# A change to a kernel

A Trainium2 kernel in raw Bass. Each change is traced through the code before it is run; then its result is given, and at the end why.

## The inputs

From the reference program:

~~~python
kernel_name = 'mk_gnn_preln_d4_gnn_r32_810f37'
~~~

The reference program's inputs, by name, type and shape:

~~~text
x: float32 [3125, 16]
src: int32 [103125]
dst: int32 [103125]
edge_attr_16: float32 [103125, 16]
L0_gnn_W1: float32 [16, 64]
L0_gnn_b1: float32 [64]
L0_gnn_W2: float32 [64, 64]
L0_gnn_b2: float32 [64]
L0_gnn_W3: float32 [64, 16]
L0_gnn_b3: float32 [16]
L1_gnn_pre_w1: float32 [16, 256]
L1_gnn_pre_b1: float32 [256]
L1_gnn_pre_w2: float32 [256, 256]
L1_gnn_pre_b2: float32 [256]
L1_gnn_conv_w: float32 [256, 256]
L1_gnn_conv_b: float32 [256]
L1_gnn_post_w1: float32 [512, 256]
L1_gnn_post_b1: float32 [256]
L1_gnn_post_w2: float32 [256, 16]
L1_gnn_post_b2: float32 [16]
L3_gnn_W_msg: float32 [16, 256]
L3_gnn_b_msg: float32 [256]
L3_gnn_W_attn: float32 [16, 256]
L3_gnn_b_attn: float32 [256]
~~~

## The kernel

This version passes the check below. Parts that the changes do not touch are left out, as marked.

~~~python
from contextlib import ExitStack
import concourse.bass as bass
from concourse import mybir
F32 = mybir.dt.float32
BF16 = mybir.dt.bfloat16
I32 = mybir.dt.int32
ALU = mybir.AluOpType
ACT = mybir.ActivationFunctionType
X = mybir.AxisListType.X
P = 128
NODES = 3125
EDGES = 103125
F = 16
TILES = -(-NODES // P)
# ... lines 15 to 28 left out
PAIR_TILES = -(-TURNS * BODY // P)
# ... lines 30 to 32 left out
BANKS = 8
CHUNKS = 7
CW = COLS // CHUNKS
SLOTS = 4
GSTEPS = -(-(EPAD + (SLOTS - 1) * (NODES + 1)) // (SLOTS * P))
GTOTAL = GSTEPS * P
BG = 5
BLK = BG * SLOTS
BLOCKS = GSTEPS // BG
TURN = 4
TURNS_IN_CHUNK = 4
CH = F * F
ROW = 3 * CH
# ... lines 46 to 51 left out
assert EPAD % GROUP == 0 and COLS % CHUNKS == 0 and GSTEPS % BG == 0 and BLOCKS % 2 == 0
# ... lines 53 to 56 left out
        self.eng, self.sem, self.n = eng, sem, 0
    def add(self, ins):
        ins.then_inc(self.sem, 1)
        self.n += 1
    def then(self, ins):
        self.add(ins)
        self.wait_all()
# ... lines 64 to 69 left out
def program(nc, io, out):
    with ExitStack() as ctx:
        def sem(name):
            return ctx.enter_context(nc.semaphore(name))
        def dram(name, shape, dt):
            return nc.dram_tensor(name, shape, dt, kind="Internal").ap()
        keep = {
            "last_row": ctx.enter_context(nc.sbuf_tensor("last_row", [P, TILES], I32)),
            "x": ctx.enter_context(nc.sbuf_tensor("x_sb", [P, TILES, F], F32)),
            "ident": ctx.enter_context(nc.sbuf_tensor("ident", [P, P], F32)),
            "ones": ctx.enter_context(nc.sbuf_tensor("ones", [P, P], F32)),
            "src": ctx.enter_context(nc.sbuf_tensor("src_order", [P, GORDER, SLOTS], mybir.dt.int16)),
        }
        d = {
# ... lines 84 to 87 left out
            "edges_order": dram("edges_order", [GORDER // TURN * P, TURN * SLOTS * KE], F32),
            "node_wide": dram("node_wide", [GTOTAL + 2], F32),
            "start_wide": dram("start_wide", [GTOTAL + 1], F32),
            "ef_order": dram("ef_order", [SLOTS * KE, GORDER, P], F32),
            "h_table": dram("h_table", [NPAD + 1, F], F32),
            "rows_state": dram("rows_state", [GTOTAL + 1, 2 * CH], F32),
            "rows_shift": dram("rows_shift", [GTOTAL, CH], F32),
        }
        with ExitStack() as graph:
# ... lines 97 to 99 left out
            keep["missing"] = graph.enter_context(nc.sbuf_tensor("missing", [P, GORDER, SLOTS], BF16))
# ... lines 101 to 112 left out
def build_edges(nc, io, keep, d, sem):
    ident, ones, edges = keep["ident"], keep["ones"], keep["edges"]
    with ExitStack() as ctx:
        def sb(name, shape, dt=F32):
            return ctx.enter_context(nc.sbuf_tensor(name, shape, dt))
# ... lines 118 to 125 left out
        with ExitStack() as prep:
            def tb(name, shape, dt=F32):
                return prep.enter_context(nc.sbuf_tensor(name, shape, dt))
# ... lines 129 to 135 left out
            pair = tb("pair", [P, PAIR_TILES])
# ... lines 137 to 146 left out
            tr = prep.enter_context(nc.psum_tensor("tr", [P, PAIR_TILES, 4, P], F32))
            with nc.Block() as block:
# ... lines 149 to 180 left out
                def _(pe):
# ... lines 182 to 186 left out
                    for k in range(PAIR_TILES):
                        for s in range(2):
                            nc.tensor.transpose(tr[:, k, s, :], t1[:, k, s * P:(s + 1) * P], ident[:, :])
                            last = nc.tensor.transpose(tr[:, k, 2 + s, :], t2[:, k, s * P:(s + 1) * P], ident[:, :])
                        last.then_inc(b_pe, 1)
                @block.vector
                def _(dve):
# ... lines 194 to 197 left out
                    v.add(nc.vector.tensor_copy(pair[:, :], pairI[:, :]))
# ... lines 199 to 203 left out
                    for k in range(PAIR_TILES):
                        v.then(nc.vector.tensor_scalar(below[:, :], cuts[:, :], pair[:, k:k + 1], None, ALU.is_le))
# ... lines 206 to 208 left out
                    v.then(nc.vector.tensor_tensor(first[:, :], pair[:, :], gidx[:, :], ALU.subtract))
# ... lines 210 to 239 left out
        acc = ctx.enter_context(nc.psum_tensor("acc", [P, BANKS, 512], F32))
        lo_far, lo_ready, q_ready = sem("lo_far"), sem("lo_ready"), sem("q_ready")
        multiplied, added = sem("multiplied"), sem("added")
        with nc.Block() as block:
# ... lines 244 to 257 left out
            def _(dve):
                dve.sem_inc(added, BANKS)
                strips = [dve.alloc_register(f"strip{k}") for k in range(BODY)]
                with dve.Fori(0, TURNS) as i:
# ... lines 262 to 267 left out
                    def add(k):
                        s16 = dve.snap(strips[k], min_val=0, max_val=COLS - W)
                        dve.wait_ge(multiplied, i * BODY + (BODY + k + 1))
                        dve.wait_ge(added, i * BODY + (BANKS + k))
                        cell = edges[:, :, bass.ds(s16, W)]
                        nc.vector.tensor_tensor(cell, acc[:, k % BANKS, 0:QW].rearrange("p (t w) -> p t w", w=W),
                                                cell, ALU.add).then_inc(added, 1)
# ... lines 275 to 283 left out
            def _(pe):
                pe.sem_inc(multiplied, BODY)
                with pe.Fori(0, TURNS) as i:
                    for k in range(BODY):
# ... lines 288 to 290 left out
                        for s in range(2):
                            ins = nc.tensor.matmul(acc[:, k % BANKS, 0:QW],
# ... lines 293 to 295 left out
def degrees(nc, io, keep, d, sem):
    ident, ones, edges, deg, indeg = (keep[n] for n in ("ident", "ones", "edges", "deg", "indeg"))
    with ExitStack() as ctx:
        def sb(name, shape, dt=F32):
            return ctx.enter_context(nc.sbuf_tensor(name, shape, dt))
# ... lines 301 to 303 left out
        sums = ctx.enter_context(nc.psum_tensor("sums", [P, CHUNKS, 512], F32))
# ... lines 305 to 307 left out
        with nc.Block() as block:
# ... lines 309 to 313 left out
            def _(pe):
                pe.wait_ge(g_ready, 1)
                times_edges(pe, nc, sums, [lambda k: ones_b[:, :]], edges, g_sum)
# ... lines 317 to 322 left out
            def _(dve):
                nc.vector.tensor_copy(ones_b[:, :], ones[:, :]).then_inc(g_ready, 1)
                nc.vector.memset(colsum[:, COLS:NPAD], 1.0).then_inc(g_row, 1)
                for n in range(CHUNKS):
                    dve.wait_ge(g_sum, n + 1)
                    nc.vector.tensor_copy(colsum[:, n * CW:(n + 1) * CW], sums[0:1, n, 0:CW]).then_inc(g_row, 1)
# ... lines 329 to 342 left out
class Fetch:
    PAIRS = GORDER // TURN // 2
    def __init__(self, nc, ctx, io, keep, d, sem):
        self.nc, self.edge_rows, self.start, self.edges_order = nc, io["edge_rows"], keep["start"], d["edges_order"]
        self.ix = [ctx.enter_context(nc.sbuf_tensor(f"ix{v}", [P, TURN], I32)) for v in range(2)]
        self.got = [ctx.enter_context(nc.sbuf_tensor(f"got{v}", [P, TURN, SLOTS * KE], F32)) for v in range(2)]
        self.gathered = [sem("y_gather0"), sem("y_gather1")]
        self.stored = [sem("y_stored0"), sem("y_stored1")]
        self.y_idx, self.y_go = sem("y_idx"), sem("y_go")
    def gather(self, pool, i, v):
# ... lines 353 to 356 left out
        pool.sem_inc(self.y_go, 1)
# ... lines 358 to 361 left out
    def gather_again(self, pool, i, v):
        pool.wait_ge(self.gathered[v], i * (16 * TURN))
        pool.wait_ge(self.stored[v], i * 16)
        self.gather(pool, i, v)
    def store(self, sp, i, v):
        sp.wait_ge(self.gathered[v], i * (16 * TURN) + 16 * TURN)
        sp.dma_start(self.edges_order[bass.ds(i * (2 * P) + v * P, P), :],
                     self.got[v][:, :, :].rearrange("p g n -> p (g n)")).then_inc(self.stored[v], 16)
    def wait_stored(self, sp, pairs):
        for v in range(2):
            sp.wait_ge(self.stored[v], 16 * pairs)
def edge_groups(nc, io, keep, d, sem):
    ones, indeg, start, missing = keep["ones"], keep["indeg"], keep["start"], keep["missing"]
    with ExitStack() as ctx:
        def sb(name, shape, dt=F32):
            return ctx.enter_context(nc.sbuf_tensor(name, shape, dt))
        upto, before = sb("upto", [P, P]), sb("before", [P, P])
# ... lines 379 to 384 left out
        total, cum, gend = sb("q_total", [P, TILES]), sb("q_cum", [P, TILES]), sb("gend", [P, TILES])
# ... lines 386 to 395 left out
        q_const, q_dve, q_ng, q_small, q_hot, q_hist, q_tot, q_offs, q_done, q_out = (
            sem("q_" + n) for n in "const dve ng small hot hist tot offs done out".split())
        with nc.Block() as block:
            @block.gpsimd
            def _(pool):
# ... lines 401 to 407 left out
                nc.gpsimd.affine_select(out=before[:, :], in_=ones[:, :], compare_op=ALU.is_ge, fill=0.0, base=-1,
                                        pattern=[[1, P]], channel_multiplier=-1).then_inc(q_const, 1)
            @block.tensor
            def _(pe):
# ... lines 412 to 421 left out
                nc.tensor.matmul(offs[:, :], before[:, :], tot2[:, :], start=True, stop=True).then_inc(q_offs, 1)
            @block.vector
            def _(dve):
                v = Line(dve, q_dve)
                v.then(nc.vector.tensor_scalar(ng[:, :], indeg[:, :], float(SLOTS - 1), None, ALU.add))
                v.then(nc.vector.tensor_copy(ngI[:, :], ng[:, :]))
                v.then(nc.vector.tensor_scalar(ngI[:, :], ngI[:, :], SLOTS.bit_length() - 1, None,
# ... lines 429 to 431 left out
                v.add(nc.vector.scalar_tensor_tensor(short[:, :], ng[:, :], -float(SLOTS), indeg[:, :],
# ... lines 433 to 437 left out
                v.then(nc.vector.tensor_copy(total[:, :], small[:, 1, :]))
                v.then(nc.vector.tensor_tensor_scan(cum[:, :], zero[:, 0:TILES], total[:, :], 0.0, ALU.add, ALU.add))
                v.then(nc.vector.tensor_tensor(cum[:, :], cum[:, :], total[:, :], ALU.subtract))
# ... lines 441 to 470 left out
                v.then(nc.vector.scalar_tensor_tensor(run[:, 1, :], number[:, :], float(SLOTS), run[:, 1, :],
# ... lines 472 to 478 left out
                for c in range(1, SLOTS):
# ... lines 480 to 510 left out
def times_edges(pe, nc, out, groups, edges, done):
    last = len(groups) - 1
    with pe.Fori(0, CHUNKS) as n:
        for g, lhs in enumerate(groups):
            for k in range(TILES):
                ins = nc.tensor.matmul(out[:, bass.ds(n, 1), 0:CW], lhs(k), edges[:, k, bass.ds(n * CW, CW)],
                                       start=(g == 0 and k == 0), stop=(g == last and k == TILES - 1))
        ins.then_inc(done, 1)
def layer0(nc, io, keep, d, sem, fetch):
    ident, ones, edges, deg, x = (keep[n] for n in ("ident", "ones", "edges", "deg", "x"))
    dis = deg[:, 0, :]
    with ExitStack() as ctx:
        def sb(name, shape, dt=F32):
            return ctx.enter_context(nc.sbuf_tensor(name, shape, dt))
# ... lines 525 to 535 left out
        acc = ctx.enter_context(nc.psum_tensor("acc0", [P, CHUNKS, 512], F32))
# ... lines 537 to 541 left out
        with nc.Block() as block:
# ... lines 543 to 566 left out
            def _(act):
                act.wait_ge(c_sq, 1)
                nc.scalar.activation(mean[:, :], mean[:, :], ACT.Sqrt).then_inc(c_sqd, 1)
                for rnd, rows in ((0, 3 * F), (1, P), (2, 3 * F)):
                    for n in range(CHUNKS):
                        act.wait_ge(c_agg, rnd * CHUNKS + n + 1)
                        nc.scalar.activation(agg[0:rows, n * CW:(n + 1) * CW], acc[0:rows, n, 0:CW],
# ... lines 574 to 576 left out
            def _(pe):
# ... lines 578 to 580 left out
                times_edges(pe, nc, acc, [lo], edges, c_agg)
# ... lines 582 to 591 left out
                times_edges(pe, nc, acc, [lo, hi], edges, c_agg)
# ... lines 593 to 611 left out
                times_edges(pe, nc, acc, [lo], edges, c_agg)
# ... lines 613 to 664 left out
def layer1_nodes(nc, io, keep, d, sem, fetch):
    ident, edges, x = keep["ident"], keep["edges"], keep["x"]
    PART = 5
    PN = PART * P
    HALF = PN // 2
    ROUNDS = TILES // PART
    with ExitStack() as ctx:
        def sb(name, shape, dt=F32):
            return ctx.enter_context(nc.sbuf_tensor(name, shape, dt))
# ... lines 674 to 681 left out
        (n_w, n_dve, n_sq, n_sqd, n_h, n_tr, n_hT, n_a, n_a1, n_h2, n_h2T, n_m, n_read, n_split, n_dh, n_dm) = (
            sem("n_" + s) for s in "w dve sq sqd h tr hT a a1 h2 h2T m read split dh dm".split())
        with nc.Block() as block:
# ... lines 685 to 712 left out
            def _(pe):
                pe.wait_ge(n_w, 16 * 6)
                pe.wait_ge(n_h, 1)
                for c in range(ROUNDS):
# ... lines 717 to 725 left out
                    for g in range(2):
                        for b in range(2):
                            ins = nc.tensor.matmul(low[:, 2 * g + b, 0:HALF], w1[:, g * P:(g + 1) * P],
                                                   hT[:, b * HALF:(b + 1) * HALF], start=True, stop=True)
                        ins.then_inc(n_a, 1)
                    pe.wait_ge(n_a1, 2 * (c + 1))
                    for g in range(2):
                        for b in range(2):
                            for k in range(2):
                                ins = nc.tensor.matmul(high[:, 2 * g + b, 0:HALF], w2[:, k, g * P:(g + 1) * P],
                                                       a1T[:, k, b * HALF:(b + 1) * HALF], start=(k == 0), stop=(k == 1))
# ... lines 737 to 745 left out
            def _(act):
# ... lines 747 to 749 left out
                for c in range(ROUNDS):
# ... lines 751 to 755 left out
                    for g in range(2):
# ... lines 757 to 759 left out
                        nc.scalar.activation(a1T[:, g, :].rearrange("p (b n) -> p b n", b=2),
                                             low[:, 2 * g:2 * g + 2, 0:HALF], ACT.Relu, bias=b1[:, g:g + 1]
                                             ).then_inc(n_a1, 1)
                    for g in range(2):
# ... lines 764 to 767 left out
                        nc.scalar.activation(h2T[:, g, :].rearrange("p (b n) -> p b n", b=2),
                                             high[:, 2 * g:2 * g + 2, 0:HALF], ACT.Identity, bias=b2[:, g:g + 1]
# ... lines 770 to 797 left out
def layer1_sum(nc, io, keep, d, sem):
# ... lines 799 to 801 left out
    with ExitStack() as ctx:
        def sb(name, shape, dt=F32):
            return ctx.enter_context(nc.sbuf_tensor(name, shape, dt))
        parts = sb("msg_parts", [P, 2, TILES, 3, P], BF16)
        stage = sb("agg_stage", [P, CW])
        got = [sb(f"got_order{v}", [P, TURN, SLOTS, KE]) for v in range(2)]
        efT = [sb(f"efT{v}", [SLOTS * KE, TURN, P]) for v in range(2)]
        rowsum, raw = sb("rowsum", [P, TILES]), sb("outdeg", [P, TILES])
        acc = ctx.enter_context(nc.psum_tensor("acc1", [P, CHUNKS, 512], F32))
        tr = ctx.enter_context(nc.psum_tensor("tr1", [SLOTS * KE, TURN, P], F32))
        m_load = [sem("m_load0"), sem("m_load1")]
        m_store, m_sum, m_evac, m_dve, m_raw, m_sqrt = (sem("m_" + n) for n in "store sum evac dve raw sqrt".split())
        u_load = [sem("u_load0"), sem("u_load1")]
        u_stored = [sem("u_stored0"), sem("u_stored1")]
        y_turned, y_evac, y_copied, y_masked = (sem("u_" + n) for n in "turned evac copied masked".split())
# ... lines 817 to 822 left out
        with nc.Block() as block:
# ... lines 824 to 854 left out
            def _(pe):
                def chunk(f, j):
# ... lines 857 to 859 left out
                    for a in range(3):
                        for k in range(TILES):
                            ins = nc.tensor.matmul(acc[:, bass.ds(j - f * CHUNKS, 1), 0:CW], parts[:, f, k, a, :],
# ... lines 863 to 879 left out
            def _(act):
# ... lines 881 to 890 left out
                for f in range(2):
                    def whole(j):
                        chunk(j)
                        nc.scalar.copy(stage[:, :], acc[:, bass.ds(j - f * CHUNKS, 1), 0:CW]).then_inc(m_evac, 1)
# ... lines 895 to 924 left out
def layer1_post(nc, io, keep, d, sem):
    ident, x = keep["ident"], keep["x"]
    with ExitStack() as ctx:
        def sb(name, shape, dt=F32):
            return ctx.enter_context(nc.sbuf_tensor(name, shape, dt))
# ... lines 930 to 937 left out
        p_w, p_tail, p_z, p_zr, p_o, p_oT, p_x, p_dve = (sem("p_" + s) for s in "w tail z zr o oT x dve".split())
# ... lines 939 to 1002 left out
def layer2(nc, io, keep, d, sem):
    ident, ones, edges, deg, x = (keep[n] for n in ("ident", "ones", "edges", "deg", "x"))
    with ExitStack() as ctx:
        def sb(name, shape, dt=F32):
            return ctx.enter_context(nc.sbuf_tensor(name, shape, dt))
# ... lines 1008 to 1011 left out
        blank = sb("blank", [1, 2 * CH])
        acc = ctx.enter_context(nc.psum_tensor("acc2", [P, CHUNKS, 512], F32))
        small = ctx.enter_context(nc.psum_tensor("small2", [P, TILES * F], F32))
        r_sel, r_dve, r_sq, r_sqd, r_parts, r_agg, r_evac, r_small, r_h, r_st, r_blank = (
            sem("r_" + s) for s in "sel dve sq sqd parts agg evac small h st blank".split())
        with nc.Block() as block:
# ... lines 1018 to 1028 left out
            def _(pool):
                nc.gpsimd.memset(blank[:, :], 0.0).then_inc(r_blank, 1)
                pool.wait_ge(r_blank, 1)
                nc.gpsimd.memset(blank[:, 0:2 * CH].rearrange("p (i a o) -> p i a o", a=2, o=F)[:, :, 0, :], 1.0
                                 ).then_inc(r_blank, 1)
            @block.tensor
            def _(pe):
                pe.wait_ge(r_parts, 1)
                times_edges(pe, nc, acc, [lambda k: parts[:, k, :]], edges, r_agg)
# ... lines 1038 to 1044 left out
            def _(act):
                for n in range(2):
                    act.wait_ge(r_sq, n + 1)
                    nc.scalar.activation(mean[:, :], mean[:, :], ACT.Sqrt).then_inc(r_sqd, 1)
                    if n == 0:
                        for c in range(CHUNKS):
                            act.wait_ge(r_agg, c + 1)
                            nc.scalar.copy(agg[:, c * CW:(c + 1) * CW], acc[0:3 * F, c, 0:CW]).then_inc(r_evac, 1)
# ... lines 1053 to 1067 left out
class Steps:
    def __init__(self, eng, sem):
        self.eng, self.sem, self.n = eng, sem, 0
    def add(self, ins):
        ins.then_inc(self.sem, 1)
        self.n += 1
        return self.n
    def wait(self, n):
        self.eng.wait_ge(self.sem, n)
    def then(self, ins):
        self.wait(self.add(ins))
    def restart(self):
        self.wait(self.n)
        self.eng.sem_clear(self.sem)
        self.n = 0
def attention(nc, io, keep, d, sem, out):
    ident, ones, x = keep["ident"], keep["ones"], keep["x"]
    with ExitStack() as ctx:
        def sb(name, shape, dt=F32, c=ctx):
            return c.enter_context(nc.sbuf_tensor(name, shape, dt))
# ... lines 1088 to 1095 left out
def attention_masks(nc, keep, d, sem, marks, merge_row, head_row, flags):
    with ExitStack() as ctx:
        def sb(name, shape, dt=F32):
            return ctx.enter_context(nc.sbuf_tensor(name, shape, dt))
# ... lines 1100 to 1104 left out
        before, this, after = (ids[:, n, :] for n in range(3))
        with nc.Block() as block:
# ... lines 1107 to 1115 left out
            @block.vector
            def _(dve):
                v = Line(dve, k_dve)
                dve.wait_ge(k_head, 1)
                v.add(nc.vector.tensor_copy(head[:, :], headI[:, :]))
                dve.wait_ge(k_load, 48)
                v.then(nc.vector.tensor_tensor(same[:, :], this, before, ALU.is_equal))
                whole, going = flags[:, 0:1], flags[:, 1:2]
                v.then(nc.vector.tensor_copy(going, same[:, 0:1]))
                v.then(nc.vector.memset(same[:, 0:1], 0.0))
                v.add(nc.vector.tensor_scalar(marks[:, :, 0], same[:, :], BIG, -BIG, ALU.mult, ALU.add))
                v.then(nc.vector.tensor_copy(marks[:, :, 1], same[:, :]))
                first, last = ids[:, 1, 0:1], ids[:, 1, GSTEPS - 1:GSTEPS]
                v.then(nc.vector.tensor_tensor(s[:, 0:1], first, last, ALU.is_equal))
                v.then(nc.vector.tensor_tensor(whole, s[:, 0:1], going, ALU.mult))
                v.then(nc.vector.tensor_scalar(t1[:, :], this, first, None, ALU.is_equal))
                v.then(nc.vector.tensor_reduce(s[:, 1:2], t1[:, :], X, ALU.add))
                v.then(nc.vector.tensor_tensor(s[:, 1:2], s[:, 1:2], head[:, :], ALU.add))
                v.add(nc.vector.tensor_copy(head_row[:, :], s[:, 1:2]))
                v.then(nc.vector.tensor_tensor(t2[:, :], this, after, ALU.is_equal))
                v.then(nc.vector.tensor_tensor(s[:, 2:3], whole, t2[:, GSTEPS - 1:GSTEPS], ALU.mult))
                v.then(nc.vector.tensor_tensor(s[:, 2:3], going, s[:, 2:3], ALU.subtract))
                v.then(nc.vector.tensor_scalar(s[:, 3:4], s[:, 2:3], -float(FAR), float(FAR), ALU.mult, ALU.add))
                v.then(nc.vector.tensor_tensor(s[:, 3:4], s[:, 3:4], s[:, 1:2], ALU.add))
                v.then(nc.vector.tensor_copy(merge_row[:, :], s[:, 3:4]))
def attention_edges(nc, io, keep, d, sem, marks, lastrow):
    src, ident = keep["src"], keep["ident"]
# ... lines 1143 to 1151 stand in the diff
        def sb(name, shape, dt=F32):
            return ctx.enter_context(nc.sbuf_tensor(name, shape, dt))
        KM = F + 2
        w = sb("w_edge", [P, 2 * CH])
        ef = [sb(f"ef{u}", [P, BG * P]) for u in range(2)]
        hs = [sb(f"hs{u}", [P, BLK, F]) for u in range(2)]
        gix = [sb(f"gix{u}", [P, BLK], I32) for u in range(2)]
        mk = [sb(f"mk{u}", [P, BG, NM]) for u in range(2)]
        e = [sb(f"e{u}", [P, BLK, 2 * CH]) for u in range(2)]
        states = [sb(f"states{u}", [P, BG, 2 * CH]) for u in range(2)]
        shifts = [sb(f"shifts{u}", [P, BG, CH]) for u in range(2)]
        scale = [sb(f"scale{u}", [P, CH]) for u in range(2)]
# ... lines 1164 to 1171 stand in the diff
        a_kept = [sem("a_kept0"), sem("a_kept1")]
        a_stored = [sem("a_stored0"), sem("a_stored1")]
        GM = 16 * BLK
        shifts_t = d["rows_shift"].rearrange("(p j) c -> p j c", p=P)
        states_t = d["rows_state"][0:GTOTAL, :].rearrange("(p j) c -> p j c", p=P)
        ef_t = d["ef_order"].rearrange("k g p -> k (g p)")
        src_t = src[:, :, :].rearrange("p g c -> p (g c)")
        def all_e2(u, g0, g1):
            return e[u][:, g0 * SLOTS:g1 * SLOTS, :].rearrange(
                "p (g c) (i a o) -> p g (c i) a o", c=SLOTS, a=2, o=F)[:, :, :, 0, :]
        def four(ap):
            return ap.rearrange("p (i a o) -> p i a o", a=2, o=F)
        def cols(b, n):
            return slice(b * n, (b + 1) * n) if isinstance(b, int) else bass.ds(b * n, n)
        def made(s):
            return ORDER.index(s) + 1
        with nc.Block() as block:
            @block.sync
            def _(sp):
                for c in range(SLOTS):
                    sp.dma_start(w[c * KE:c * KE + KM, :], io["w_edge"]).then_inc(a_w, 16)
                def features(u, b):
                    sp.dma_start(ef[u][:, :], ef_t[:, cols(b, BG * P)]).then_inc(a_ef[u], 16)
                def store_shifts(u, b):
# ... lines 1196 to 1202 stand in the diff
                sp.wait_ge(a_mult, BLK)
                features(0, 2)
                store_shifts(0, 0)
                sp.wait_ge(a_mult, 2 * BLK)
                features(1, 3)
                store_shifts(1, 1)
                store_states(0, 0)
                with sp.Fori(1, BLOCKS // 2 - 1) as i:
                    for u in range(2):
                        sp.wait_ge(a_mult, i * 2 * BLK + (u + 1) * BLK)
                        features(u, i * 2 + (2 + u))
                        store_shifts(u, i * 2 + u)
                        store_states(1 - u, i * 2 + (u - 1))
                store_shifts(0, BLOCKS - 2)
                store_states(1, BLOCKS - 3)
                store_shifts(1, BLOCKS - 1)
                store_states(0, BLOCKS - 2)
                store_states(1, BLOCKS - 1)
                for u in range(2):
                    sp.wait_ge(a_kept[u], 16 * (BLOCKS // 2))
                    sp.wait_ge(a_stored[u], 16 * (BLOCKS // 2) + 16)
            @block.gpsimd
            def _(pool):
                def gather(u, b, copies):
                    pool.wait_ge(a_gix[u], copies)
                    pool.sem_inc(a_go, 1)
                    for s in range(BLK):
                        nc.gpsimd.indirect_dma_start(
                            out=hs[u][:, s, :], out_offset=None, in_=d["h_table"],
                            in_offset=bass.IndirectOffsetOnAxis(ap=gix[u][:, s:s + 1], axis=0)).then_inc(a_gather[u], 16)
                def turn(k):
                    for u in range(2):
                        pool.wait_ge(a_gather[u], k * GM + GM)
                        pool.wait_ge(a_read_v, k * 2 * NV + NV * (u + 2))
                        pool.wait_ge(a_read_s, k * 2 * NS + NS * (u + 2))
                        gather(u, k * 2 + (u + 2), k + 2)
                gather(0, 0, 1)
                gather(1, 1, 1)
                turn(0)
                with pool.Fori(1, BLOCKS // 2 - 1) as k:
                    turn(k)
            @block.tensor
            def _(pe):
                def product(u, s, bank):
                    g, k = s // SLOTS, s % SLOTS * KE
                    nc.tensor.matmul(wps[:, bank, :], ef[u][k:k + KM, g * P:(g + 1) * P],
                                     w[k:k + KM, :], start=True, stop=True).then_inc(a_mult, 1)
                def for_dve(u, b, n, free):
                    pe.wait_ge(a_read_v, b * NV + free)
                    s0, s1, bank = VOPS[n]
                    for s in range(s0, s1):
                        product(u, s, bank + s - s0)
                def for_act(u, b, slots):
                    for s in slots:
                        n = BYACT.index(s)
# ... lines 1258 to 1265 stand in the diff
                    ins.then_inc(a_sum, 1)
# ... lines 1267 to 1284 stand in the diff
                pe.wait_ge(a_w, 16 * SLOTS)
                pe.wait_ge(a_ef[0], 16)
                period(0, 0, None)
                pe.wait_ge(a_ef[1], 16)
                period(1, 1, None)
# ... lines 1290 to 1298 stand in the diff
                def multiply(u, b, steps):
                    for s in steps:
                        act.wait_ge(a_mult, b * BLK + made(s))
                        bank = VBANKS + BYACT.index(s) % 2
                        for f in range(F):
                            at = slice(f * 2 * F, (f + 1) * 2 * F)
                            ins = nc.scalar.mul(e[u][:, s, at], wps[:, bank, at], hs[u][:, s, f:f + 1])
                        ins.then_inc(a_read_s, 1)
                def exponentials(u, b):
                    act.wait_ge(a_sub, b * (BG + 1) + 1)
                    nc.scalar.activation(scale[u][:, :], scale[u][:, :], ACT.Exp).then_inc(a_exp, 1)
                    for n, g in enumerate(reversed(range(BG))):
                        act.wait_ge(a_sub, b * (BG + 1) + (n + 2))
                        e2 = all_e2(u, g, g + 1)[:, 0, :, :]
                        nc.scalar.activation(e2, e2, ACT.Exp).then_inc(a_exp, 1)
                act.sem_inc(a_read_s, NS)
                act.wait_ge(a_gather[0], GM)
# ... lines 1316 to 1327 stand in the diff
                    turn(1, i * 2 + 1, i * GM + 2 * GM)
                turn(0, BLOCKS - 2, BLOCKS // 2 * GM)
# ... lines 1330 to 1339 stand in the diff
                        wps[:, bank:bank + s1 - s0, :].rearrange("p s (i c) -> p (s i) c", c=2 * F),
                        bc(hs[u][:, s0:s1, :].rearrange("p s i -> p (s i)"), 2, 2 * F), ALU.mult
                    ).then_inc(a_read_v, 1)
                def masks(v, u, b):
                    v.add(nc.vector.tensor_copy(mk[u][:, :, :], marks[:, cols(b, BG), :]))
                def gather_index(u, b):
# ... lines 1346 to 1362 stand in the diff
                                                                ALU.add, ALU.max))
                def down(u, g):
                    return nc.vector.scalar_tensor_tensor(
                        shift(u, g - 1), shift(u, g), mk[u][:, g, 0:1], shift(u, g - 1), ALU.add, ALU.max)
                def downs(v, u, b):
                    for g in (4, 3, 2):
                        v.then(down(u, g))
                    down(u, 1).then_inc(a_shift, 1)
                    dve.wait_ge(a_shift, b + 1)
                def subtract(u, g):
                    e2 = e[u][:, g * SLOTS:(g + 1) * SLOTS, :].rearrange("p c (i a o) -> p c i a o", a=2, o=F)[
                        :, :, :, 0, :]
                    nc.vector.tensor_tensor(e2, e2, bc(shift(u, g), 1, SLOTS), ALU.subtract).then_inc(a_sub, 1)
                def rescale(u):
# ... lines 1377 to 1397 stand in the diff
                        ins = nc.vector.scalar_tensor_tensor(states[u][:, g, :], states[u][:, g - 1, :],
# ... lines 1399 to 1406 stand in the diff
                v.add(nc.vector.memset(states[1][:, BG - 1, :], 0.0))
                v.add(nc.vector.memset(shifts[1][:, BG - 1, :], 0.0))
                masks(v, 0, 0)
                dve.wait_ge(a_gather[0], GM)
                gather_index(0, 2)
# ... lines 1412 to 1419 stand in the diff
                rescale(0)
                for g in reversed(range(BG)):
                    subtract(0, g)
                dve.wait_ge(a_gather[1], GM)
# ... lines 1424 to 1465 stand in the diff
                    block_step(v, 0, i * 2 + 2, i + 1)
                    block_step(v, 1, i * 2 + 3, i + 1)
# ... lines 1468 to 1478 stand in the diff
def attention_merge(nc, keep, d, sem, merge_row, head_row, flags, lastrow):
    ident, ones = keep["ident"], keep["ones"]
    with ExitStack() as ctx:
        def sb(name, shape, dt=F32):
            return ctx.enter_context(nc.sbuf_tensor(name, shape, dt))
        heads = sb("heads", [P, ROW])
        flat = sb("flat", [P, 2, 3, CH])
        diag = sb("diag", [P, 2, P])
        mask = sb("mask", [P, 2, P])
        cols = sb("cols", [P, 12, P])
        sh = sb("sh", [P, 2, P])
        tmp = sb("mtmp", [P, 2, 4, P])
        acc = sb("macc", [P, 2, 2, P])
        joined = sb("joined", [P, 2, 2, P])
        prod = sb("mprod", [P, P])
        outrow = sb("outrow", [P, 2 * CH])
        tps = ctx.enter_context(nc.psum_tensor("tps", [P, 12, P], F32))
        mps = ctx.enter_context(nc.psum_tensor("mps", [P, 2, P], F32))
        ops = ctx.enter_context(nc.psum_tensor("mops", [P, 4, P], F32))
        j_load, j_dve, j_flat, j_tr, j_in, j_exp, j_ready, j_back, j_row, j_out = (
            sem("j_" + s) for s in "load dve flat tr in exp ready back row out".split())
        with nc.Block() as block:
            @block.gpsimd
            def _(pool):
                nc.gpsimd.indirect_dma_start(
                    out=heads[:, 0:2 * CH], out_offset=None, in_=d["rows_state"],
                    in_offset=bass.IndirectOffsetOnAxis(ap=head_row[:, 0:1], axis=0)).then_inc(j_load, 16)
                nc.gpsimd.indirect_dma_start(
                    out=heads[:, 2 * CH:ROW], out_offset=None, in_=d["rows_shift"],
# ... lines 1508 to 1533 left out
            def _(dve):
                v = Line(dve, j_dve)
                dve.wait_ge(j_load, 32)
                for c, r in ((0, lastrow), (1, heads)):
                    v.add(nc.vector.tensor_copy(flat[:, c, 0, :], r[:, 2 * CH:ROW]))
                    v.add(nc.vector.tensor_copy(
                        flat[:, c, 1:3, :].rearrange("p a (i o) -> p a i o", o=F),
                        r[:, 0:2 * CH].rearrange("p (i a o) -> p a i o", a=2, o=F)))
# ... lines 1542 to 1558 left out
                for g in range(2):
                    for k in range(2):
                        own = cols[:, 2 * (k + 1) + g, :]
                        v.then(nc.vector.tensor_tensor(own, own, tmp[:, g, 0, :], ALU.mult))
                        v.then(nc.vector.tensor_tensor_scan(acc[:, k, g, :], tmp[:, g, 1, :], own, 0.0,
# ... lines 1564 to 1572 left out
                for g in range(2):
                    for k in range(2):
                        first = cols[:, 6 + 2 * (k + 1) + g, :]
                        v.then(nc.vector.tensor_tensor(prod[:, 1:P], acc[:, k, g, 0:P - 1], tmp[:, g, 3, 1:P], ALU.mult))
# ... lines 1577 to 1579 left out
                dve.sem_inc(j_ready, 1)
                dve.wait_ge(j_back, 1)
                nc.vector.tensor_copy(outrow[:, 0:2 * CH].rearrange("p (i a o) -> p a i o", a=2, o=F),
                                      ops[:, :, :].rearrange("p (a g) (i o) -> p a (g i) o", a=2, o=F)
                                      ).then_inc(j_row, 1)
def attention_out(nc, keep, d, sem, out):
# ... lines 1586 to 1589 left out
    with ExitStack() as ctx:
        def sb(name, shape, dt=F32):
            return ctx.enter_context(nc.sbuf_tensor(name, shape, dt))
        t = sb("t_rows", [P, 2, PART, 2 * CH])
        inv = sb("inv", [P, PART, CH])
# ... lines 1595 to 1599 left out
        with nc.Block() as block:
# ... lines 1601 to 1617 left out
            def _(dve):
                v = Line(dve, z_dve)
                for r in range(ROUNDS):
                    dve.wait_ge(z_load[r % 2], 16 * PART * (r // 2 + 1))
                    both = t[:, r % 2, :, :].rearrange("p t (i a o) -> p (t i) a o", a=2, o=F)
                    flat = inv[:, :, :].rearrange("p t (i o) -> p (t i) o", o=F)
                    v.then(nc.vector.reciprocal(flat, both[:, :, 0, :]))
                    v.then(nc.vector.tensor_tensor(flat, flat, both[:, :, 1, :], ALU.mult))
# ... lines 1626 to 1629 left out
def kernel(**inputs):
# ... lines 1631 to 1642 left out
    more = EPAD + SLOTS - EDGES
    src_more = np.concatenate([src, np.full(more, NODES, np.int32)]).reshape(EPAD + SLOTS, 1)
    ef_more = np.concatenate([ef, np.zeros((more, F), ef.dtype)])
    fixed = np.zeros((EPAD + SLOTS, KE - F - 1), ef.dtype)
# ... lines 1647 to 1650 left out
    wa = np.concatenate([wa, np.ones((1, CH), wa.dtype), ba[None]])
    wm = np.concatenate([wm, np.zeros((1, CH), wm.dtype), bm[None]])
    arrays["w_edge"] = np.stack([wa.reshape(F + 2, F, F), wm.reshape(F + 2, F, F)], axis=2).reshape(F + 2, 2 * CH)
# ... lines 1654 to 1662 left out
~~~

## The check

Each version is built for the chip and then run in the instruction-level simulator with its race detector on. The run must end, and the outputs must be finite and agree with the reference within bounds. A version can fail by a data race, a semaphore race, a deadlock, NaN or inf, wrong values, a read of memory that it has not written, or a refusal by the build. The simulator fills memory that was never written with NaN and refuses most reads of bytes that still belong to an earlier tile.

## Change 1, to the kernel above

~~~diff
--- before.py
+++ after.py
@@ -1143,9 +1143,11 @@
     VOPS = [(0, 4, 0), (4, 6, 0), (8, 10, 2), (10, 12, 0), (16, 18, 2)]
     EARLY, LATE3, LATE4 = (6, 7), (12, 13, 14, 15), (18, 19)
     BYACT = [*EARLY, *LATE3, *LATE4]
-    ORDER = [0, 1, 2, 3, 6, 7, 4, 5, 8, 9, 10, 11, 12, 13, 16, 17, 14, 15, 18, 19]
+    ORDER = [6, 7, 0, 1, 2, 3, 4, 5, 8, 9, 12, 13, 10, 11, 16, 17, 14, 15, 18, 19]
     NV, NS = len(VOPS), len(BYACT)
     VBANKS = 4
+    BYPE = 3
+    SUM_READ = (2, 3, 6)
     NM = 2
     assert BG == 5 and SLOTS == 4 and sorted(ORDER) == list(range(BLK))
     with ExitStack() as ctx:
@@ -1164,8 +1166,8 @@
         pairs = sb("pairs", [P, BG, 2 * F, F])
         wps = ctx.enter_context(nc.psum_tensor("wps", [P, VBANKS + 2, 2 * CH], F32))
         sums = ctx.enter_context(nc.psum_tensor("slot_sums", [P, 2, 2 * CH], F32))
-        a_w, a_mult, a_read_v, a_read_s, a_sub, a_exp, a_weighed, a_sum, a_acc, a_shift, a_last, a_step, a_go = (
-            sem("a_" + s) for s in "w mult read_v read_s sub exp weighed sum acc shift last step go".split())
+        a_w, a_mult, a_read_v, a_read_s, a_sub, a_exp, a_weighed, a_sum, a_halved, a_acc, a_shift, a_last, a_step, a_go = (
+            sem("a_" + s) for s in "w mult read_v read_s sub exp weighed sum halved acc shift last step go".split())
         a_gix = [sem("a_gix0"), sem("a_gix1")]
         a_ef = [sem("a_ef0"), sem("a_ef1")]
         a_gather = [sem("a_gather0"), sem("a_gather1")]
@@ -1196,7 +1198,7 @@
                     sp.wait_ge(a_shift, b + 1)
                     sp.dma_start(shifts_t[:, cols(b, BG), :], shifts[u][:, :, :]).then_inc(a_kept[u], 16)
                 def store_states(u, b):
-                    sp.wait_ge(a_acc, b * BG + (BG + 2))
+                    sp.wait_ge(a_acc, b * BG + 2 * BG)
                     sp.dma_start(states_t[:, cols(b, BG), :], states[u][:, :, :]).then_inc(a_stored[u], 16)
                 features(0, 0)
                 features(1, 1)
@@ -1258,8 +1260,8 @@
                         pe.wait_ge(a_read_s, b * NS + (NS + n - 1))
                         product(u, s, VBANKS + n % 2)
                 def summed(u, b, g):
-                    pe.wait_ge(a_weighed, b * BG + (g + 1))
-                    pe.wait_ge(a_acc, b * BG + (g + 1))
+                    pe.wait_ge(a_weighed, b * BYPE + (g + 1))
+                    pe.wait_ge(a_acc, b * BG + SUM_READ[g])
                     for c in range(SLOTS):
                         ins = nc.tensor.matmul(sums[:, (u + g) % 2, :], ident[:, :], e[u][:, g * SLOTS + c, :],
                                                start=(c == 0), stop=(c == SLOTS - 1))
@@ -1267,18 +1269,16 @@
                 def period(u, b, before):
                     def add(g):
                         if before is not None:
-                            summed(u, before, g)
-                    for_dve(u, b, 0, NV)
+                            summed(1 - u, before, g)
                     add(0)
                     add(1)
                     for_act(u, b, (6, 7))
+                    for_dve(u, b, 0, NV)
                     add(2)
                     for_dve(u, b, 1, NV + 1)
                     for_dve(u, b, 2, NV + 1)
-                    add(3)
+                    for_act(u, b, (12, 13))
                     for_dve(u, b, 3, NV + 2)
-                    for_act(u, b, (12, 13))
-                    add(4)
                     for_dve(u, b, 4, NV + 3)
                     for_act(u, b, (14, 15))
                     for_act(u, b, (18, 19))
@@ -1290,9 +1290,9 @@
                 with pe.Fori(0, BLOCKS // 2 - 1) as i:
                     for u in range(2):
                         pe.wait_ge(a_ef[u], i * 16 + 32)
-                        period(u, i * 2 + (2 + u), i * 2 + u)
+                        period(u, i * 2 + (2 + u), i * 2 + (1 + u))
                 for u in range(2):
-                    for g in range(BG):
+                    for g in range(BYPE):
                         summed(u, BLOCKS - 2 + u, g)
             @block.scalar
             def _(act):
@@ -1316,12 +1316,12 @@
                 multiply(0, 0, BYACT)
                 def turn(u, b, gathered):
                     act.wait_ge(a_gather[1 - u], gathered)
-                    act.wait_ge(a_sum, b * BG + 2)
+                    act.wait_ge(a_sum, b * BYPE + 2)
                     multiply(1 - u, b + 1, EARLY)
                     exponentials(u, b)
-                    act.wait_ge(a_sum, b * BG + 4)
+                    act.wait_ge(a_acc, b * BG + 4)
                     multiply(1 - u, b + 1, LATE3)
-                    act.wait_ge(a_sum, b * BG + 5)
+                    act.wait_ge(a_halved, b + 1)
                     multiply(1 - u, b + 1, LATE4)
                 with act.Fori(0, BLOCKS // 2 - 1) as i:
                     turn(0, i * 2, i * GM + GM)
@@ -1330,10 +1330,8 @@
                 exponentials(1, BLOCKS - 1)
             @block.vector
             def _(dve):
-                def multiply(u, b, n, free=None):
+                def multiply(u, b, n):
                     s0, s1, bank = VOPS[n]
-                    if free is not None:
-                        dve.wait_ge(a_sum, free)
                     dve.wait_ge(a_mult, b * BLK + made(s1 - 1))
                     nc.vector.tensor_tensor(
                         e[u][:, s0:s1, :].rearrange("p s (i c) -> p (s i) c", c=2 * F),
@@ -1346,17 +1344,14 @@
                     nc.vector.tensor_copy(gix[u][:, :], src_t[:, cols(b, BLK)]).then_inc(a_gix[u], 1)
                 def shift(u, g):
                     return shifts[u][:, g, :].rearrange("p (i o) -> p i o", o=F)
-                def largest(v, u, b):
-                    dve.wait_ge(a_read_v, b * NV + 2 * NV)
-                    v.wait(v.n)
-                    for g0, g1, read in ((0, 3, len(EARLY)), (3, BG, NS)):
-                        dve.wait_ge(a_read_s, b * NS + (NS + read))
-                        e2 = all_e2(u, g0, g1)
-                        v.then(nc.vector.tensor_tensor(pairs[:, g0:g1, :, :], e2[:, :, 0:2 * F, :],
-                                                       e2[:, :, 2 * F:4 * F, :], ALU.max))
-                        v.add(nc.vector.tensor_tensor(
-                            shifts[u][:, g0:g1, :].rearrange("p g (i o) -> p g i o", o=F),
-                            pairs[:, g0:g1, 0:F, :], pairs[:, g0:g1, F:2 * F, :], ALU.max))
+                def largest(v, u, b, g0, g1, read):
+                    dve.wait_ge(a_read_s, b * NS + (NS + read))
+                    e2 = all_e2(u, g0, g1)
+                    v.then(nc.vector.tensor_tensor(pairs[:, g0:g1, :, :], e2[:, :, 0:2 * F, :],
+                                                   e2[:, :, 2 * F:4 * F, :], ALU.max))
+                    return v.add(nc.vector.tensor_tensor(
+                        shifts[u][:, g0:g1, :].rearrange("p g (i o) -> p g i o", o=F),
+                        pairs[:, g0:g1, 0:F, :], pairs[:, g0:g1, F:2 * F, :], ALU.max))
                 def up(v, u, g):
                     before = shift(u, g - 1) if g else shift(1 - u, BG - 1)
                     return v.add(nc.vector.scalar_tensor_tensor(shift(u, g), before, mk[u][:, g, 0:1], shift(u, g),
@@ -1377,21 +1372,39 @@
                     nc.vector.scalar_tensor_tensor(
                         scale[u][:, :].rearrange("p (i o) -> p i o", o=F), shift(1 - u, BG - 1), mk[u][:, 0, 0:1],
                         shift(u, 0), ALU.add, ALU.subtract).then_inc(a_sub, 1)
-                def weigh(v, u, b, stored):
+                HALF = SLOTS * CH
+                def group(u, g):
+                    return e[u][:, g * SLOTS:(g + 1) * SLOTS, :].rearrange("p c n -> p (c n)")
+                def weigh(v, u, b):
                     dve.wait_ge(a_exp, (b + 1) * (BG + 1))
-                    both = e[u][:, :, :].rearrange("p (g c) (i a o) -> p g (c i) a o", c=SLOTS, a=2, o=F)
                     for g in range(BG):
-                        nc.vector.tensor_tensor(both[:, g, :, 1, :], both[:, g, :, 0, :],
-                                                both[:, g, :, 1, :], ALU.mult).then_inc(a_weighed, 1)
-                    dve.wait_ge(a_acc, b * BG + 2)
+                        pair = e[u][:, g * SLOTS:(g + 1) * SLOTS, :].rearrange("p c (i a o) -> p (c i) a o", a=2, o=F)
+                        ins = nc.vector.tensor_tensor(pair[:, :, 1, :], pair[:, :, 0, :], pair[:, :, 1, :], ALU.mult)
+                        if g < BYPE:
+                            ins.then_inc(a_weighed, 1)
+                        else:
+                            v.add(ins)
+                def halve(u, g):
+                    both = group(u, g)
+                    return nc.vector.tensor_tensor(both[:, 0:HALF], both[:, 0:HALF], both[:, HALF:2 * HALF], ALU.add)
+                def quarter(v, u, g):
+                    both = group(u, g)
+                    v.add(nc.vector.tensor_tensor(both[:, 0:HALF // 2], both[:, 0:HALF // 2],
+                                                  both[:, HALF // 2:HALF], ALU.add))
+                def carry(v, u, b, stored):
+                    dve.wait_ge(a_acc, b * BG + BG)
                     dve.wait_ge(a_stored[u], stored)
                     v.add(nc.vector.tensor_tensor(
                         four(states[u][:, 0, :]), four(states[1 - u][:, BG - 1, :]),
                         bc(scale[u][:, :].rearrange("p (i o) -> p i o", o=F), 2, 2), ALU.mult))
-                def accumulate(u, b, g):
-                    total = sums[:, (u + g) % 2, :]
-                    dve.wait_ge(a_sum, b * BG + (BG + g + 1))
-                    dve.wait_ge(a_acc, b * BG + (g + 2))
+                def accumulate(v, u, b, g):
+                    if g < BYPE:
+                        total = sums[:, (u + g) % 2, :]
+                        dve.wait_ge(a_sum, b * BYPE + (BYPE + g + 1))
+                    else:
+                        total = e[u][:, g * SLOTS, :]
+                        v.wait(v.n)
+                    dve.wait_ge(a_acc, b * BG + (g + BG))
                     if g == 0:
                         ins = nc.vector.tensor_tensor(states[u][:, 0, :], states[u][:, 0, :], total, ALU.add)
                     else:
@@ -1399,8 +1412,9 @@
                                                              mk[u][:, g, 1:2], total, ALU.mult, ALU.add)
                     ins.then_inc(a_acc, 1)
                 v = Steps(dve, a_step)
-                dve.sem_inc(a_acc, 2)
-                dve.sem_inc(a_sum, BG)
+                dve.sem_inc(a_acc, BG)
+                dve.sem_inc(a_sum, BYPE)
+                dve.sem_inc(a_halved, 1)
                 for u in range(2):
                     dve.sem_inc(a_stored[u], 16)
                     gather_index(u, u)
@@ -1412,8 +1426,9 @@
                 dve.sem_inc(a_read_v, NV)
                 for n in range(NV):
                     multiply(0, 0, n)
-                largest(v, 0, 0)
-                v.wait(v.n)
+                dve.wait_ge(a_read_v, 2 * NV)
+                largest(v, 0, 0, 0, 3, len(EARLY))
+                v.wait(largest(v, 0, 0, 3, BG, NS))
                 for g in range(BG):
                     v.wait(up(v, 0, g))
                 downs(v, 0, 0)
@@ -1424,42 +1439,54 @@
                 for n in range(NV):
                     multiply(1, 1, n)
                 def block_step(v, u, b, i, more=True):
+                    w = 1 - u
                     if not isinstance(b, int) or b < BLOCKS - 2:
                         gather_index(u, b + 2)
-                    weigh(v, 1 - u, b - 1, i * 16 + 16 * u)
+                    weigh(v, w, b - 1)
+                    v.wait(v.n)
+                    v.add(halve(w, 3))
+                    carry(v, w, b - 1, i * 16 + 16 * u)
                     masks(v, u, b)
+                    halve(w, 4).then_inc(a_halved, 1)
                     if not isinstance(i, int) or i > 0:
                         dve.wait_ge(a_kept[u], i * 16)
-                    largest(v, u, b)
-                    v.wait(v.n)
-                    shifted = None
-                    for g in range(BG):
-                        if shifted is not None:
-                            v.wait(shifted)
-                        shifted = up(v, u, g)
-                        if g < 2:
-                            accumulate(1 - u, b - 1, g)
+                    dve.wait_ge(a_read_v, b * NV + 2 * NV)
+                    largest(v, u, b, 0, 3, len(EARLY))
+                    found = largest(v, u, b, 3, BG, NS)
+                    v.wait(found)
+                    shifted = up(v, u, 0)
+                    quarter(v, w, 3)
                     v.wait(shifted)
+                    shifted = up(v, u, 1)
+                    accumulate(v, w, b - 1, 0)
+                    v.wait(shifted)
+                    for g in range(2, BG):
+                        v.wait(up(v, u, g))
                     downs(v, u, b)
                     rescale(u)
                     if more:
-                        dve.wait_ge(a_gather[1 - u], (i + (1 + u)) * GM)
-                    def next_block(n, g):
+                        dve.wait_ge(a_gather[w], (i + (1 + u)) * GM)
+                    def next_block(n):
                         if more:
-                            multiply(1 - u, b + 1, n, b * BG + (g + 1))
+                            multiply(w, b + 1, n)
                     subtract(u, 4)
                     subtract(u, 3)
-                    accumulate(1 - u, b - 1, 2)
+                    dve.wait_ge(a_sum, b * BYPE + 1)
+                    next_block(0)
                     subtract(u, 2)
-                    next_block(0, 0)
+                    accumulate(v, w, b - 1, 1)
                     subtract(u, 1)
+                    accumulate(v, w, b - 1, 2)
                     subtract(u, 0)
-                    next_block(1, 1)
-                    accumulate(1 - u, b - 1, 3)
-                    next_block(2, 2)
-                    next_block(3, 2)
-                    accumulate(1 - u, b - 1, 4)
-                    next_block(4, 4)
+                    accumulate(v, w, b - 1, 3)
+                    next_block(1)
+                    dve.wait_ge(a_halved, b + 1)
+                    quarter(v, w, 4)
+                    next_block(2)
+                    accumulate(v, w, b - 1, 4)
+                    next_block(3)
+                    dve.wait_ge(a_acc, b * BG + BG)
+                    next_block(4)
                 block_step(v, 1, 1, 0)
                 v.restart()
                 with dve.Fori(0, BLOCKS // 2 - 2) as i:
@@ -1468,11 +1495,16 @@
                     v.restart()
                 block_step(v, 0, BLOCKS - 2, BLOCKS // 2 - 1)
                 block_step(v, 1, BLOCKS - 1, BLOCKS // 2 - 1, more=False)
-                weigh(v, 1, BLOCKS - 1, 16 * (BLOCKS // 2))
+                weigh(v, 1, BLOCKS - 1)
+                carry(v, 1, BLOCKS - 1, 16 * (BLOCKS // 2))
+                v.wait(v.n)
+                for g in range(BYPE, BG):
+                    v.then(halve(1, g))
+                    quarter(v, 1, g)
                 v.wait(v.n)
                 for g in range(BG):
-                    accumulate(1, BLOCKS - 1, g)
-                dve.wait_ge(a_acc, BLOCKS * BG + 2)
+                    accumulate(v, 1, BLOCKS - 1, g)
+                dve.wait_ge(a_acc, BLOCKS * BG + BG)
                 nc.vector.tensor_copy(lastrow[:, 0:2 * CH], states[1][:, BG - 1, :]).then_inc(a_last, 1)
                 nc.vector.tensor_copy(lastrow[:, 2 * CH:ROW], shifts[1][:, BG - 1, :]).then_inc(a_last, 1)
                 dve.wait_ge(a_last, 2)
~~~

### Trace

1. The diff in order.
 - ORDER is permuted; BYPE=3 and SUM_READ=(2,3,6) are new.
 - Semaphore a_halved is new.
 - store_states waits for a_acc at b*BG+2*BG.
 - summed() waits on a_weighed with stride BYPE and on a_acc with SUM_READ.
 - period() now calls summed(1 - u, before, g) for g 0 to 2, and its product order changes.
 - The PE loop passes i*2+(1+u) as `before`; the PE tail sums three groups for each of the last two blocks.
 - ACT's turn() waits on a_sum, a_acc and a_halved.
 - DVE multiply loses its a_sum wait; largest is split in two; weigh, halve, quarter, carry and accumulate are new or rewritten.
 - The initial values become a_acc=5, a_sum=3, a_halved=1.
 - block_step and the DVE tail are reordered.

2. ORDER against period(). The PE issues act (6,7), op 0 (0-3), op 1 (4,5), op 2 (8,9), act (12,13), op 3 (10,11), op 4 (16,17), act (14,15), act (18,19). ORDER lists 6,7,0,1,2,3,4,5,8,9,12,13,10,11,16,17,14,15,18,19. The two agree, so made() counts correctly.

3. PSUM wps banks. Op 0 uses banks 0-3 and waits a_read_v at NV, everything of earlier blocks. Op 1 uses 0-1 and op 2 uses 2-3, both at NV+1, after op 0 is read. Op 3 uses 0-1 at NV+2, after op 1; op 4 uses 2-3 at NV+3, after op 2. No bank is rewritten early.

4. PSUM sums banks. Block b uses banks u, 1-u, u; block b+1 uses 1-u, u, 1-u. After accumulate(b,g) a_acc is 5b+5+g+1. summed(b,0) reuses the bank of (b-1,1), read at 5b+2; summed(b,1) that of (b-1,2), read at 5b+3; summed(b,2) that of (b,0), read at 5b+6. SUM_READ is exactly 2,3,6, so this closes.

5. Can ACT overwrite e too early? EARLY slots 6,7 lie in group 1, and a_sum at 3b+2 means group 1 of block b-1 is summed. LATE3 is group 3, and a_acc at 5b+4 follows accumulate(b-1,3), which itself waited for quarter(3). LATE4 slots 18,19 are read by halve(w,4), which raises a_halved to b+1 (step 1 gives 2). Each overwrite has its wait.

6. DVE read-after-write, which the Trainium skill's Vector engine page says needs a semaphore even on the same engine. weigh of groups 3 and 4 counts in v and `v.wait(v.n)` follows before halve(w,3). quarter(w,3) follows `v.wait(found)`, a count above halve(w,3). quarter(w,4) follows the a_halved wait, and accumulate for g 3 and 4 waits v.n. carry is counted in v before `found`, so accumulate 0 sees states[w][0]. The new operands are SBUF tensors, with at most one PSUM input. These dependencies are covered.

7. Which block does the PE sum, and when? The prologue is unchanged: `period(0, 0, None)` and `period(1, 1, None)`, with no sum in either. The first loop call, i=0 and u=0, is period(0, 2, 1). Its first work is add(0), that is summed(1, 1, 0). The next, u=1, is period(1, 3, 2), which sums block 2. A middle trip i=5 sums 11 and 12. The last trip i=BLOCKS//2-2 sums BLOCKS-3 and BLOCKS-2, and the tail sums BLOCKS-2 and BLOCKS-1. Block 0 is therefore never summed, and BLOCKS-2 is summed twice. The question is whether any wait depends on this.

8. The startup values up to that point.
 - DVE: a_sum=3, a_acc=5, a_halved=1. It multiplies block 0, finds shifts, subtracts, and multiplies block 1.
 - PE: period(0,0) completes. period(1,1) act (6,7) waits a_read_s at 8+8-1=15, and ACT's initial 8 plus 8 from block 0 meets it. Slots 12,13 wait 17 and 18, met by EARLY of block 1.
 - ACT: turn(0,0) waits a_sum 2, a_acc 4 and a_halved 1, all satisfied by the initial values, so block 1 is multiplied in full.
 Nothing stops here.

9. DVE enters `block_step(v, 1, 1, 0)` with u=1, w=0. weigh(v,0,0) waits a_exp 6, which exponentials(0,0) delivers. It increments a_weighed three times, to 3. carry(0,0) waits a_acc 5 and a_stored[0] 16, both initial. largest for block 1 waits a_read_v 15 and a_read_s 24, both met. Then accumulate(v, 0, 0, 0) runs `dve.wait_ge(a_sum, b * BYPE + (BYPE + g + 1))`, which is a_sum >= 4. a_sum is 3.

10. Who raises a_sum to 4? Only summed() on the PE. After its a_ef[0] wait of 32 (features(0,2) is issued after a_mult 20), the PE is at summed(1,1,0): `pe.wait_ge(a_weighed, b * BYPE + (g + 1))`, that is 1*3+1=4. a_weighed is 3. The fourth increment comes from weigh of block 1, which is called in block_step for block 2, after the DVE's blocked accumulate. Each waits for the other.

11. Can another engine break it? ACT's turn(1,1) waits a_sum 1*3+2=5, so it stops as well. GpSimd only gathers, SP only moves data, and neither increments a_sum or a_weighed. Were the DVE past the accumulate, next_block(0) would still need a_mult 2*20+6=46 while the PE has issued 40 products and holds block 2 behind the same a_weighed wait. The cycle is structural and independent of timing.

12. Weighing. Bank reuse, slot overwrites and same-engine dependencies close in steps 3 to 6. The shifted `before` index closes a cycle on every schedule: PE at a_weighed >= 4, DVE at a_sum >= 4. The duplicated and missing sums would spoil values later, but the run should not get that far. The forecast is a deadlock at block 1 of the attention edge pass.

Verdict before the run: it deadlocks (chance of passing: 3 in 100).

### Result

The version deadlocked.

~~~text
DeadlockException: Deadlock detected!
simulate(): machine quiescent with 5 timeline(s) still parked — deadlock:
  Core 0: DVE waits for PE, PE waits for DVE.
  The program has branches, so an instruction said to be still to come may never run.
  Core 0: DVE is stuck at I-8168 (EventSemaphore, just before kernel.py:1409): a_sum (Sem211) is 3 and must be >= 4. PE I-7146 (Matmult, kernel.py:1266) would add 1, but comes 4 instructions after I-9540, where PE is stuck; 11 more instructions would add to it.
  Core 0: PE is stuck at I-9540 (FusedRegOps, just before kernel.py:1266): a_weighed (Sem210) is 3 and must be >= 4. DVE I-8241 (TensorTensor, kernel.py:1382) would add 1, but comes 37 instructions after I-8168, where DVE is stuck; 14 more instructions would add to it.
  Core 0: PL is stuck at I-9537 (FusedRegOps): a_read_v (Sem206) is 15 and must be >= 20. DVE I-8191 (TensorTensor, kernel.py:1336) would add 1, but comes 13 instructions after I-8168, where DVE is stuck; 19 more instructions would add to it.
  Core 0: SP is stuck at I-6549 (DMACopy, kernel.py:1199): a_shift (Sem214) is 1 and must be >= 2. DVE I-8183 (TensorScalarPtr, kernel.py:1360) would add 1, but comes 8 instructions after I-8168, where DVE is stuck; 4 more instructions would add to it.
  Core 0: ACT is stuck at I-9552 (FusedRegOps, just before kernel.py:1305): a_sum (Sem211) is 3 and must be >= 5. PE I-7146 (Matmult, kernel.py:1266) would add 1, but comes 4 instructions after I-9540, where PE is stuck; 11 more instructions would add to it.
~~~

## Trying a fix

Steps 7, 9 and 10 found it: DVE holds at a_sum 3 of 4, PE at a_weighed 3 of 4, because `i * 2 + (1 + u)` names block 1. Block 2's period must sum block 0 from `e[u]`; an earlier period(1, 1, 0) would block products the DVE prologue needs before weighing.

~~~diff
--- before.py
+++ after.py
@@ -1270,5 +1270,5 @@
                     def add(g):
                         if before is not None:
-                            summed(1 - u, before, g)
+                            summed(u, before, g)
                     add(0)
                     add(1)
@@ -1291,5 +1291,5 @@
                     for u in range(2):
                         pe.wait_ge(a_ef[u], i * 16 + 32)
-                        period(u, i * 2 + (2 + u), i * 2 + (1 + u))
+                        period(u, i * 2 + (2 + u), i * 2 + u)
                 for u in range(2):
                     for g in range(BYPE):
~~~

The first loop sum now needs a_weighed 1, already reached, and raises a_sum to 4. The loop sums blocks 0 to BLOCKS-3 and the tail the last two, each once, with matching `e` parity. For block b, SUM_READ asks for counts of the previous block's accumulates, or of accumulate 0 of b, which precedes next_block(0). The new halving and quartering order was partly hidden by the deadlock and remains the main risk; its recounted waits close. Chance of passing: 90 in 100.

The patched version passed the check.

The run confirms that the deadlock is gone and that outputs agree in the simulator; the patched version was not run on a chip. The patch cures the fault and adds no wait. It takes back only the shifted block, so block b's period sums block b-2 again, while the three-group PE sums and the DVE halving stay. The two hunks were tested together, neither alone.

## Why change 1 failed

The rule comes from the code: a wait is dead when its only supplier stands behind another wait that needs this one's result. Before the change `period(u, i * 2 + (2 + u), i * 2 + u)` summed a block whose weighing was not behind that sum. A chip would hang too, since the Trainium skill's page on debugging hangs names an unsatisfiable set of semaphore waits as a cause.

The trace in hindsight. The forecast was right. Step 7 found the shifted `before`, and steps 9 and 10 turned it into the cycle. Step 11's wait for ACT is also what the message prints. Its 46 recounts: slot 3 is sixth in `ORDER`, and 2*20+6=46. Step 7's second fault, block 0 never summed and BLOCKS-2 summed twice, is absent from the patched version, whose loop sums blocks 0 to BLOCKS-3 and whose tail sums the last two. The failing run stopped before that fault could show. The bank, slot and same-engine checks of steps 3 to 6 concern waits whose lines the patch leaves alone, and the passing run supports them in the simulator. The patch does change the block by which step 4's `a_acc` wait in `summed` counts. Step 5's reading of `a_sum` at 3b+2 holds for block 0 only with the patch, since change 1 never sums that block.

To carry over. When a change shifts which block a pipelined loop consumes, list the blocks that prologue, loop and tail cover. Then compute the first loop call's waits, and check that their supplier does not stand behind a wait on that same call's result.
